# A change to a kernel

A Trainium2 kernel in raw Bass. Each change is traced through the code before it is run; then its result is given, and at the end why.

## The inputs

From the reference program:

~~~python
kernel_name = 'mk_adaln_ffn_d2_seqx_r4_bd91c2'
~~~

The reference program's inputs, by name, type and shape:

~~~text
x: float32 [128, 64, 1024]
cond_128: float32 [128, 128]
fside_S_0: float32 [64]
L0_cond_W0: float32 [128, 128]
L0_cond_b0: float32 [128]
L0_cond_W1: float32 [128, 128]
L0_cond_b1: float32 [128]
L0_cond_W2: float32 [128, 8]
L0_cond_b2: float32 [8]
L0_cond_weight: float32 [8, 64, 64, 1]
L0_cond_bias_k: float32 [8, 64]
L0_ffn_W_base: float32 [1024, 1024]
L0_ffn_b_base: float32 [1024]
L0_ffn_W_gate: float32 [8, 1024]
L0_ffn_W_thr: float32 [1, 1024]
L0_ffn_b_thr: float32 [1]
L0_ffn_A: float32 [8, 16, 1024]
L0_ffn_B: float32 [8, 1024, 16]
L1_cond_weight: float32 [64, 16, 9]
L1_cond_c_weight: float32 [64, 128]
L1_ffn_gate_w: float32 [8, 1024]
L1_ffn_base_w: float32 [1024, 1024]
L1_ffn_base_b: float32 [1024]
L1_ffn_lora_A: float32 [8, 16, 1024]
L1_ffn_lora_B: float32 [8, 1024, 16]
~~~

## The kernel

This version passes the check below. Parts that the changes do not touch are left out, as marked.

~~~python
import concourse.bass as bass
from concourse import mybir
from contextlib import ExitStack
F32 = mybir.dt.float32
F32R = mybir.dt.float32r
U32 = mybir.dt.uint32
ALU = mybir.AluOpType
ACT = mybir.ActivationFunctionType
AX = mybir.AxisListType
P = 128
C = 64
H = 1024
KT = H // P
HB = 512
E_, R_ = 8, 16
ER = E_ * R_
NAG = (ER + E_ + 2, ER + E_)
G, GC = 4, 16
TAPS, PAD = 9, 4
BR = 8
Q = H // BR
EIGHTHS = ((0, 3), (3, 6), (6, 8))
BANK0 = tuple(a * H // BR for a, _ in EIGHTHS)
UP_EIGHTHS = (0, 1, 2, 6, 3, 4, 5, 7)
BANKN = tuple((b - a) * H // BR for a, b in EIGHTHS)
NW = H + NAG[0]
BG = P // GC
QP = Q + 1
XW = BG * QP
MODES = 8
MIX_AFTER = (0, 1, 2, 3)
MIX_AFTER_FIRST = (1, 3, 4, 5)
TURN_AFTER, UP_AFTER = 4, 5
PIECES = 4
NC = 4
CH = H // NC
def bcast(ap, axis, n):
    v = ap.unsqueeze(axis)
    shape = list(v.shape)
    shape[axis] = n
    return v.broadcast_to(shape)
def build(nc, x, condw, condr, mixw, l0w, l0b, l0B, convw, l1w, l1b, l1B, out):
    NT = x.shape[0]
    STEPS = NT // P
    x1 = nc.dram_tensor("x1_scratch", [NT, H], F32).ap()
    rows = nc.dram_tensor("row_scratch", [2, STEPS, P], F32).ap()
    atts = nc.dram_tensor("att_scratch", [2, STEPS, MODES], F32).ap()
    with ExitStack() as ctx:
        def sb(name, shape, dt=F32):
            return ctx.enter_context(nc.sbuf_tensor(name, shape, dt))
        def sem(name):
            return ctx.enter_context(nc.semaphore(name))
        stage = sb("stage", [P, KT, NW])
        Whi, Wlo = sb("Whi", [P, KT, NW], F32R), sb("Wlo", [P, KT, NW], F32R)
        Bhi, Blo = sb("Bhi", [P, 2, H], F32R), sb("Blo", [P, 2, H], F32R)
        CT = sb("CT", [P, G, 2, 2, P], F32R)
        bias = sb("bias", [P, H])
        Xraw = sb("Xraw", [P, 2, XW])
        Xhi, Xlo = sb("Xhi", [P, XW], F32R), sb("Xlo", [P, XW], F32R)
        Y = sb("Y", [P, H])
        Yhi, Ylo = sb("Yhi", [P, 2, H], F32R), sb("Ylo", [P, 2, H], F32R)
        res = sb("res", [P, 2, H])
        outb = sb("outb", [P, 2, H])
        row = sb("row", [P, 2, P])
        attb = sb("attb", [P, STEPS, MODES])
        mixT = sb("mixT", [P, MODES, C])
        prod = sb("prod", [P, MODES, C])
        agg = sb("agg", [P, C])
        M = sb("M", [P, 2, P], F32R)
        ag = sb("ag", [P, NAG[0]])
# ... lines 71 to 82 left out
        psB = ctx.enter_context(nc.psum_tensor("psB", [P, 6, HB], F32))
        psT = ctx.enter_context(nc.psum_tensor("psT", [P, 2, HB], F32))
        psG, psW = psB[:, 0, :], psB[:, 1, :]
        def turned(par):
            return psB[:, 3 * par + 2, BANKN[2]:BANKN[2] + P]
# ... lines 88 to 102 left out
        craw = flat[:, H:H + G * 2 * P].rearrange("p (g w n) -> p g w n", g=G, w=2)
# ... lines 104 to 107 left out
        l1s_in, conv_zero, conv_in = sem("l1s_in"), sem("conv_zero"), sem("conv_in")
# ... lines 109 to 112 left out
        s_hi, s_lo, s_loP = sem("s_hi"), sem("s_lo"), sem("s_loP")
        base_tile = sem("base_tile")
        x_loaded = [sem(f"x_loaded{p}") for p in range(2)]
        g_loaded = [sem(f"g_loaded{p}") for p in range(2)]
        r_loaded = [sem(f"r_loaded{p}") for p in range(2)]
        row_loaded = [sem(f"row_loaded{p}") for p in range(2)]
        stored = [sem(f"stored{p}") for p in range(2)]
        pad_zero = sem("pad_zero")
        x_hi, x_lo = sem("x_hi"), sem("x_lo")
        prod_ready, agg_ready, m_hi, m_lo = sem("prod_ready"), sem("agg_ready"), sem("m_hi"), sem("m_lo")
        mixed, y_part, y_chunk, yhi_half, ylo_half = sem("mixed"), sem("y_part"), sem("y_chunk"), sem("yhi_half"), sem("ylo_half")
# ... lines 124 to 128 left out
        res_ready, rest_added, o_done = sem("res_ready"), sem("rest_added"), sem("o_done")
        def as_f32(ap):
            return ap.bitcast(F32)
        def run(eng, step):
            def layer(n):
                return n // STEPS if 0 <= n < 2 * STEPS else None
            def peeled(n):
                step(n // 2, n % 2, *(layer(n + d) for d in (-1, 0, 1, 2)))
            for lay in range(2):
                first = lay * STEPS
                peeled(first)
                peeled(first + 1)
                with eng.Fori(first // 2 + 1, (first + STEPS) // 2 - 1) as j:
                    step(j, 0, lay, lay, lay, lay)
                    step(j, 1, lay, lay, lay, lay)
                peeled(first + STEPS - 2)
                peeled(first + STEPS - 1)
        def before(j, par):
            return (j, 0) if par else (j - 1, 1)
        def after(j, par):
            return (j + 1, 0) if par else (j, 1)
        block = ctx.enter_context(nc.Block())
        @block.sync
        def _(sp):
            def load_x(j, par, layer):
                n = 2 * j + par
                if layer == 0:
                    sp.dma_start(Xraw[:, par, 0:H], x[bass.ds(n * P, P), :]).then_inc(x_loaded[par], 16)
                else:
                    dst = Xraw[:, par, :].rearrange("p (b q) -> p b q", b=BG)
                    m = n - STEPS
                    src = x1[bass.ds(m * P, P), :].rearrange("(b i) (r q) -> r i b q", b=BG, r=BR)
                    for r in range(BR):
                        first = 1 if r < PAD else 0
                        sp.dma_start(dst[r * GC:(r + 1) * GC, :, first:first + Q], src[(r + PAD) % BR])\
                            .then_inc(g_loaded[par], 16)
                sp.dma_start(row[:, par, :], rows[layer, bass.ds(n - layer * STEPS, 1), :].rearrange("a t -> (a t)")
                             .partition_broadcast(P)).then_inc(row_loaded[par], 16)
            sp.dma_start(conds, condw).then_inc(cond_in, 16)
            sp.dma_start(Xraw[:, 0, 0:H], x[0:P, :]).then_inc(x_loaded[0], 16)
            def load_w(ks):
                for k in ks:
                    sp.dma_start(stage[:, k, 0:NW - 1], l0w[k * P:(k + 1) * P, :]).then_inc(w_in[k], 16)
# ... lines 172 to 184 left out
            for par in range(2):
                sp.dma_start(row[:, par, :], rows[0, par, :].partition_broadcast(P)).then_inc(row_loaded[par], 16)
            load_w(range(3, 5))
            sp.dma_start(Xraw[:, 1, 0:H], x[P:2 * P, :]).then_inc(x_loaded[1], 16)
            load_w(range(5, KT))
            sp.dma_start(b0raw, l0B).then_inc(b0_in, 16)
            sp.dma_start(bias[:, :], l0b.partition_broadcast(P)).then_inc(bias_in, 16)
            def step(j, par, lay0, lay, lay1, lay2):
                n = 2 * j + par
                if lay2 is not None:
                    sp.wait_ge(x_hi, n + 1)
                    sp.wait_ge(x_lo, n + 1)
                    if lay == 0:
                        sp.wait_ge(res_ready, n + 1)
                    sp.wait_ge(y_chunk, NC * n + NC)
                    if lay2 == 1:
                        if lay == 0:
                            sp.wait_ge(pad_zero, par + 1)
                        sp.wait_ge(stored[par], 16 * (j - STEPS // 2 + 2))
                    load_x(j + 1, par, lay2)
                if lay == 0 and isinstance(j, int) and n == 0:
# ... lines 206 to 209 left out
                    sp.wait_ge(conv_zero, 1)
                    for r in range(BR):
                        to = craw[r * GC:(r + 1) * GC, :, :, :].rearrange("p g w (t o) -> p g w t o", o=GC)
                        sp.dma_start(to[:, :, 0, 0:r + 1, :], convw[:, :, BR - r:BR + 1, :]).then_inc(conv_in, 16)
                        sp.dma_start(to[:, :, 1, r:BR, :], convw[:, :, 0:BR - r, :]).then_inc(conv_in, 16)
                if isinstance(j, int) and n == STEPS - 1:
                    sp.dma_start(bias[:, :], l1b.partition_broadcast(P)).then_inc(bias_in, 16)
                if lay0 is not None:
                    store(*before(j, par), lay0)
                if isinstance(j, int) and n in (1, STEPS - 2):
                    if n > 1:
                        sp.wait_ge(s_hi, 3)
                        sp.wait_ge(s_loP, 2)
                    for k in range(0, KT // 2) if n == 1 else range(KT // 2, KT):
                        sp.dma_start(stage[:, k, 0:H + NAG[1]], l1w.rearrange("(p k) n -> p k n", p=P)[:, k, :])\
                            .then_inc(w_in[k], 16)
                if lay1 == 1:
                    sp.dma_start(res[:, 1 - par, :], x1[bass.ds((n + 1 - STEPS) * P, P), :])\
                        .then_inc(r_loaded[1 - par], 16)
            def store(j, par, layer):
                n = 2 * j + par
                sp.wait_ge(o_done, n + 1)
                to = x1 if layer == 0 else out
                sp.dma_start(to[bass.ds((n - layer * STEPS) * P, P), :], outb[:, par, :]).then_inc(stored[par], 16)
            run(sp, step)
            store(STEPS - 1, 1, 1)
# ... lines 236 to 238 left out
        def _(pool):
# ... lines 240 to 243 left out
            for e in range(E_):
                last = pool.memset(iota[:, e:e + 1], float(e))
            last.then_inc(consts, 1)
            pool.memset(as_f32(M[:, :, :]), 0.0)
            pool.memset(stage[:, :, NW - 1:NW], 0.0).then_inc(consts, 1)
            def split_lo(k, layer):
                pool.wait_ge(w_hi, KT * layer + k + 1)
                w = H + NAG[layer]
                pool.tensor_tensor(Wlo[:, k, 0:w], stage[:, k, 0:w], as_f32(Whi[:, k, 0:w]), ALU.subtract)\
                    .then_inc(w_loP, 1)
            def low_x(j, par, layer):
                n = 2 * j + par
                w = (H if layer == 0 else XW) // PIECES
                pool.wait_ge(x_hi, n + 1)
                for i in range(PIECES):
                    piece = slice(i * w, (i + 1) * w)
                    last = pool.tensor_tensor(Xlo[:, piece], Xraw[:, par, piece], as_f32(Xhi[:, piece]), ALU.subtract)
                last.then_inc(x_lo, 1)
            low_x(0, 0, 0)
            for k in range(1, KT // 2, 2):
# ... lines 264 to 268 left out
            def residual(j, par, layer):
                n = 2 * j + par
                if layer == 0:
# ... lines 272 to 274 left out
                    for i in range(PIECES):
                        r = slice(i * BR // PIECES, (i + 1) * BR // PIECES)
                        last = pool.tensor_tensor(res[:, par, :].rearrange("p (r q) -> p r q", r=BR)[:, r, :],
                                                  Xraw[:, par, 0:H].rearrange("p (q r) -> p r q", r=BR)[:, r, :],
                                                  bias[:, :].rearrange("p (r q) -> p r q", r=BR)[:, r, :], ALU.add)
                    last.then_inc(res_ready, 1)
                else:
                    if isinstance(j, int) and n == STEPS:
                        pool.wait_ge(bias_in, 32)
                    pool.wait_ge(r_loaded[par], 16 * (j - STEPS // 2 + 1))
                    for i in range(PIECES):
                        piece = slice(i * H // PIECES, (i + 1) * H // PIECES)
                        last = pool.tensor_tensor(res[:, par, piece], res[:, par, piece], bias[:, piece], ALU.add)
                    last.then_inc(res_ready, 1)
            residual(0, 0, 0)
            def step(j, par, lay0, lay, lay1, lay2):
                n = 2 * j + par
                if isinstance(j, int) and n == 0:
                    pool.wait_ge(w_hi, KT)
                    pool.wait_ge(w_lo, KT // 2)
                    pool.wait_ge(w_loP, KT // 2)
                    pool.memset(craw, 0.0).then_inc(conv_zero, 1)
                if isinstance(j, int) and n in (STEPS - 2, STEPS - 1):
                    pool.wait_ge(x_hi, n + 1)
                    pool.wait_ge(x_lo, n + 1)
                    pool.wait_ge(res_ready, n + 1)
                    v = Xraw[:, par, :].rearrange("p (b q) -> p b q", b=BG)
                    pool.memset(v[:, :, 0:QP:Q], 0.0).then_inc(pad_zero, 1)
                if isinstance(j, int) and n == STEPS - 1:
                    for k in range(1, KT - 2, 2):
                        split_lo(k, 1)
# ... lines 306 to 311 left out
                if isinstance(j, int) and n == 1:
                    pool.wait_ge(s_hi, 2)
                    pool.tensor_tensor(Blo[:, 1, :], b1raw, as_f32(Bhi[:, 1, :]), ALU.subtract).then_inc(s_loP, 1)
                    pool.wait_ge(s_hi, 3)
                    pool.tensor_tensor(CT[:, :, :, 1, :], craw, as_f32(CT[:, :, :, 0, :]), ALU.subtract)\
                        .then_inc(s_loP, 1)
            run(pool, step)
        @block.scalar
        def _(act):
            act.dma_start(condrs, condr.partition_broadcast(P)).then_inc(condr_in, 16)
            for a in range(2):
                act.dma_start(mixT[a * C:(a + 1) * C, :, :], mixw).then_inc(mix_in, 16)
            def high_x(j, par, layer):
                n = 2 * j + par
                if layer == 0:
                    act.wait_ge(x_loaded[par], 16 * (j + 1))
                    w = H
                else:
                    act.wait_ge(g_loaded[par], 16 * BR * (j - STEPS // 2 + 1))
                    w = XW
                if not (isinstance(n, int) and n == 0):
                    act.wait_ge(mixed, NC * n)
                nc.scalar.copy(Xhi[:, 0:w], Xraw[:, par, 0:w]).then_inc(x_hi, 1)
            def high_m(n):
                act.wait_ge(agg_ready, n + 1)
                nc.scalar.copy(M[0:C, 0, 0:C], agg[0:C, :])
                nc.scalar.copy(M[C:P, 0, C:P], agg[C:P, :]).then_inc(m_hi, 1)
            def split_y(j, par, layer, halves):
                n = 2 * j + par
                if 0 in halves and not (isinstance(j, int) and j == 0):
                    act.wait_ge(base_done, n - 1)
                for h in halves:
                    act.wait_ge(y_chunk, NC * n + (2 * h + 2 if layer == 0 else NC))
                    nc.scalar.copy(Yhi[:, par, h * HB:(h + 1) * HB], Y[:, h * HB:(h + 1) * HB])\
                        .then_inc(yhi_half, 1)
            def split_w(k, layer):
                act.wait_ge(w_in[k], 16 * (layer + 1))
                if layer:
                    if k < KT - 1:
                        act.wait_ge(base_tile, k + 1)
                    else:
                        act.wait_ge(base_done, STEPS)
                w = H + NAG[layer]
                nc.scalar.copy(Whi[:, k, 0:w], stage[:, k, 0:w]).then_inc(w_hi, 1)
            act.wait_ge(mm_cond, 1)
            nc.scalar.activation(h0, psG[:, 0:P], ACT.Gelu, bias=b0s).then_inc(act_cond, 1)
            act.wait_ge(mm_cond, 3)
            nc.scalar.activation(h1, psW[:, 0:P], ACT.Gelu, bias=b1s).then_inc(act_cond, 1)
            high_x(0, 0, 0)
            act.wait_ge(dve_cond, 2)
            for a in range(2):
                nc.scalar.activation(ex[:, a, :], lg[:, a, :], ACT.Exp, bias=nmx2[:, a:a + 1],
                                     accum_out=sum2[:, a:a + 1]).then_inc(act_cond, 1)
            act.wait_ge(consts, 3)
            for k in range(2):
                split_w(k, 0)
# ... lines 368 to 373 left out
            for k in range(KT // 2, KT):
                split_w(k, 0)
            act.wait_ge(b0_in, 16)
            nc.scalar.copy(Bhi[:, 0, :], b0raw).then_inc(s_hi, 1)
            def step(j, par, lay0, lay, lay1, lay2):
                n = 2 * j + par
                last_of_0 = isinstance(j, int) and n == STEPS - 1
                if lay0 is not None:
                    weigh(*before(j, par), lay0)
                if last_of_0:
                    for k in range(KT // 2):
                        split_w(k, 1)
                if lay1 is not None:
                    split_y(*after(j, par), lay1, range(0, 1))
                if lay2 is not None and not last_of_0:
                    high_x(j + 1, par, lay2)
                if lay0 is not None:
                    high_ht(*before(j, par))
                if lay1 is not None:
                    split_y(*after(j, par), lay1, range(1, 2))
# ... lines 394 to 399 left out
                if isinstance(j, int) and n == 1:
                    act.wait_ge(l1s_in, 16)
                    nc.scalar.copy(Bhi[:, 1, :], b1raw).then_inc(s_hi, 1)
                    act.wait_ge(conv_in, 16 * 2 * BR)
                    nc.scalar.copy(CT[:, :, :, 0, :], craw).then_inc(s_hi, 1)
                if isinstance(j, int) and n == STEPS - 1:
                    for k in range(KT - 2, KT):
                        split_w(k, 1)
            def weigh(j, par, layer):
                n = 2 * j + par
                if layer == 0:
                    act.wait_ge(nmax_ready, n + 1)
                    nc.scalar.activation(eg, ag[:, ER:ER + E_], ACT.Exp, bias=nmax, accum_out=den[:, 0:1])
                    nc.scalar.activation(texp, ag[:, ER + E_:ER + E_ + 1], ACT.Exp, bias=nbthr, scale=-1.0)\
                        .then_inc(exp_ready, 1)
                else:
                    act.wait_ge(diff_ready, n - STEPS + 1)
                    nc.scalar.activation(e2, diff, ACT.Exp).then_inc(exp2_ready, 1)
            def high_ht(j, par):
                n = 2 * j + par
                act.wait_ge(tr_done, n + 1)
                nc.scalar.copy(HThi[:, :], turned(par)).then_inc(ht_hi, 1)
            run(act, step)
            weigh(STEPS - 1, 1, 1)
            high_ht(STEPS - 1, 1)
        @block.vector
        def _(dve):
            def mixing_matrix(n):
                nc.vector.tensor_tensor(prod[:, :, :], mixT[:, :, :], bcast(attv(n), 2, C), ALU.mult)\
                    .then_inc(prod_ready, 1)
                dve.wait_ge(prod_ready, n + 1)
                if not (isinstance(n, int) and n == 0):
                    dve.wait_ge(m_hi, n)
                nc.vector.tensor_reduce(agg[:, :], prod[:, :, :].rearrange("p k o -> p o k"), AX.X, ALU.add)\
                    .then_inc(agg_ready, 1)
            def low_m(n):
                dve.wait_ge(agg_ready, n + 1)
                dve.wait_ge(m_hi, n + 1)
                nc.vector.tensor_tensor(M[0:C, 1, 0:C], agg[0:C, :], as_f32(M[0:C, 0, 0:C]), ALU.subtract)
                nc.vector.tensor_tensor(M[C:P, 1, C:P], agg[C:P, :], as_f32(M[C:P, 0, C:P]), ALU.subtract)\
                    .then_inc(m_lo, 1)
            def attv(n):
                if isinstance(n, int):
                    return attb[:, n, :]
                return attb[:, bass.ds(n, 1), :].rearrange("p a k -> p (a k)")
            def evacuate_y(j, par, layer, chunks):
                n = 2 * j + par
                if 0 in chunks:
                    dve.wait_ge(row_loaded[par], 16 * (j + 1))
                for c in chunks:
                    h = c // 2
                    dve.wait_ge(mixed, NC * n + c + 1)
                    if not (isinstance(n, int) and n == 0):
                        dve.wait_ge(yhi_half, 2 * n + (h - 1 if layer == 0 else 0))
                    bank = psT[:, c % 2, :].rearrange("p (b s n) -> p b s n", b=2, s=2)
                    if layer == 0:
                        y = Y[:, c * CH:(c + 1) * CH].rearrange("p (b n) -> p b n", b=2)
                        add = bcast(row[:, par, :], 1, 2)
                        parts = (bank[:, :, 0, :], bank[:, :, 1, :])
                    else:
                        y = Y[:, :].rearrange("p (t b o) -> p b t o", t=BR, b=BG)[:, 2 * c:2 * c + 2]
                        add = bcast(row[:, par, c * 2 * GC:(c + 1) * 2 * GC].rearrange("p (b o) -> p b o", b=2), 2, BR)
                        parts = tuple(bank[:, :, s, :].rearrange("p b (t o) -> p b t o", t=BR) for s in range(2))
                    nc.vector.tensor_tensor(y, parts[0], add, ALU.add).then_inc(y_part, 1)
                    dve.wait_ge(y_part, NC * n + c + 1)
                    nc.vector.tensor_tensor(y, parts[1], y, ALU.add).then_inc(y_chunk, 1)
            def split_y(j, par, layer, halves):
                n = 2 * j + par
                for h in halves:
                    dve.wait_ge(y_chunk, NC * n + (2 * h + 2 if layer == 0 else NC))
                    dve.wait_ge(yhi_half, 2 * n + h + 1)
                    nc.vector.tensor_tensor(Ylo[:, par, h * HB:(h + 1) * HB], Y[:, h * HB:(h + 1) * HB],
                                            as_f32(Yhi[:, par, h * HB:(h + 1) * HB]), ALU.subtract)\
                        .then_inc(ylo_half, 1)
            def split_w(k, layer):
                dve.wait_ge(w_hi, KT * layer + k + 1)
                w = H + NAG[layer]
                nc.vector.tensor_tensor(Wlo[:, k, 0:w], stage[:, k, 0:w], as_f32(Whi[:, k, 0:w]), ALU.subtract)\
                    .then_inc(w_lo, 1)
            def add_rest(j, par):
                n = 2 * j + par
                r0, r1 = EIGHTHS[2]
                rest = res[:, par, r0 * Q:r1 * Q]
                dve.wait_ge(res_ready, n + 1)
                nc.vector.tensor_tensor(rest, psB[:, 3 * par + 2, 0:BANKN[2]], rest, ALU.add).then_inc(rest_added, 1)
            def emit(j, par, layer):
                n = 2 * j + par
                dve.wait_ge(up_done, n + 1)
                dve.wait_ge(rest_added, n + 1)
                if not (isinstance(j, int) and j == 0):
                    dve.wait_ge(stored[par], 16 * j)
                to = outb[:, par, :].rearrange("p (r q) -> p r q" if layer == 0 else "p (q r) -> p r q", r=BR)
                for b, (r0, r1) in enumerate(EIGHTHS):
                    if b < 2:
                        product = psB[:, 3 * par + b, 0:BANKN[b]].rearrange("p (r q) -> p r q", q=Q)
                    else:
                        product = psB[:, 3 * par:3 * par + 2, BANKN[0]:HB]
                    last = nc.vector.tensor_tensor(
                        to[:, r0:r1, :], product,
                        res[:, par, :].rearrange("p (r q) -> p r q", r=BR)[:, r0:r1, :], ALU.add)
                last.then_inc(o_done, 1)
            dve.wait_ge(condr_in, 16)
            dve.wait_ge(mm_cond, 4)
            nc.vector.tensor_tensor(lg, psG[0:STEPS, 128:144].rearrange("p (a k) -> p a k", a=2),
                                    bcast(b2s[:, 0:E_], 1, 2), ALU.add).then_inc(dve_cond, 1)
            dve.wait_ge(dve_cond, 1)
            nc.vector.tensor_reduce(nmx2, lg, AX.X, ALU.max, negate=True).then_inc(dve_cond, 1)
            dve.wait_ge(act_cond, 4)
            nc.vector.reciprocal(rec2, sum2).then_inc(dve_cond, 1)
# ... lines 509 to 574 left out
            def weigh(j, par, layer):
                n = 2 * j + par
                w = NAG[layer]
                bank = psB[:, 3 * par + 2, BANKN[2]:BANKN[2] + w]
                dve.wait_ge(base_done, n + 1)
                nc.vector.tensor_copy(ag[:, 0:w], bank).then_inc(ag_copied, 1)
                (gates0 if layer == 0 else gates1)(j, par, bank[:, ER:ER + E_]).then_inc(wts_ready, 1)
                dve.wait_ge(wts_ready, n + 1)
                dve.wait_ge(ag_copied, n + 1)
                if not (isinstance(n, int) and n == 0):
                    dve.wait_ge(tr_done, n)
                nc.vector.tensor_tensor(hw[:, :].rearrange("p (e r) -> p e r", e=E_),
                                        ag[:, 0:ER].rearrange("p (e r) -> p e r", e=E_),
                                        bcast(wts, 2, R_), ALU.mult).then_inc(hw_ready, 1)
            def low_ht(j, par):
                n = 2 * j + par
                dve.wait_ge(ht_hi, n + 1)
                nc.vector.tensor_tensor(HTlo[:, :], turned(par), as_f32(HThi[:, :]), ALU.subtract).then_inc(ht_lo, 1)
            def step(j, par, lay0, lay, lay1, lay2):
                n = 2 * j + par
# ... lines 595 to 610 left out
                    split_w(2, 1)
                if lay1 == 0:
                    split_y(*after(j, par), lay1, range(0, 1))
                if lay1 is not None:
                    evacuate_y(*after(j, par), lay1, range(3, NC))
                if lay1 == 1:
                    split_y(*after(j, par), lay1, range(0, 1))
                if lay0 is not None:
                    low_ht(*before(j, par))
                    add_rest(*before(j, par))
                if lay1 is not None:
                    split_y(*after(j, par), lay1, range(1, 2))
                if lay2 == 0:
                    low_m(n + 2)
                if last_of_0:
                    split_w(4, 1)
                if lay0 is not None:
                    emit(*before(j, par), lay0)
            run(dve, step)
            weigh(STEPS - 1, 1, 1)
            low_ht(STEPS - 1, 1)
            add_rest(STEPS - 1, 1)
            emit(STEPS - 1, 1, 1)
        @block.tensor
        def _(pe):
            mm = nc.tensor.matmul
            def mix(j, par, layer, c):
                n = 2 * j + par
                if c == 0:
                    pe.wait_ge(x_hi, n + 1)
                    pe.wait_ge(x_lo, n + 1)
                    if layer == 0:
                        pe.wait_ge(m_hi, n + 1)
                        pe.wait_ge(m_lo, n + 1)
                    elif isinstance(j, int) and n == STEPS:
                        pe.wait_ge(s_hi, 3)
                        pe.wait_ge(s_loP, 2)
                if not (isinstance(n, int) and n == 0 and c < 2):
                    pe.wait_ge(y_chunk, NC * n + c - 1)
                for t in range(2):
                    to = psT[:, c % 2, t * 2 * P:(t + 1) * 2 * P]
                    k = 2 * c + t
                    if layer == 0:
                        xs = slice(k * P, (k + 1) * P)
                        mm(to, Xhi[:, xs], M[:, :, :].rearrange("p s n -> p (s n)"), start=True, stop=False)
                        last = mm(to[:, 0:P], Xlo[:, xs], M[:, 0, :], start=False, stop=True)
                    else:
                        g = k % G
                        for w in range(2):
                            xs = slice(k * QP + w, k * QP + w + Q)
                            mm(to, Xhi[:, xs], CT[:, g, w, :, :].rearrange("p s n -> p (s n)"),
                               start=(w == 0), stop=False)
                            last = mm(to[:, 0:P], Xlo[:, xs], CT[:, g, w, 0, :], start=False, stop=(w == 1))
                last.then_inc(mixed, 1)
            def base(j, par, layer, k):
                n = 2 * j + par
                if k % (KT // 2) == 0:
                    pe.wait_ge(yhi_half, 2 * n + 1 + 2 * k // KT)
                    pe.wait_ge(ylo_half, 2 * n + 1 + 2 * k // KT)
                if k == 0 and not (isinstance(j, int) and j == 0):
                    pe.wait_ge(o_done, n - 1)
                if isinstance(j, int) and n in (0, STEPS):
                    pe.wait_ge(w_hi, KT * layer + k + 1)
                    pe.wait_ge(w_loP if k % 2 else w_lo, KT // 2 * layer + k // 2 + 1)
                yh, yl = Yhi[:, par, k * P:(k + 1) * P], Ylo[:, par, k * P:(k + 1) * P]
                for y, w in ((yh, Whi), (yh, Wlo), (yl, Whi)):
                    for b in range(3):
                        cols = BANKN[b] + (NAG[layer] if b == 2 else 0)
                        last = mm(psB[:, 3 * par + b, 0:cols], y, w[:, k, BANK0[b]:BANK0[b] + cols],
                                  start=(k == 0 and y is yh and w is Whi), stop=(b == 2 and k == KT - 1 and y is yl))
                if isinstance(j, int) and n == STEPS - 1 and k < KT - 1:
                    last.then_inc(base_tile, 1)
                if k == KT - 1:
                    last.then_inc(base_done, 1)
            def turn(j, par):
                n = 2 * j + par
                pe.wait_ge(hw_ready, n + 1)
                if isinstance(n, int) and n == 0:
                    pe.wait_ge(consts, 1)
                mm(turned(par), hw[:, :], ident[:, :], start=True, stop=True, is_transpose=True).then_inc(tr_done, 1)
            def up(j, par, layer):
                n = 2 * j + par
                if isinstance(n, int) and n == 0:
                    pe.wait_ge(s_hi, 1)
                    pe.wait_ge(s_lo, 1)
                pe.wait_ge(ht_hi, n + 1)
                pe.wait_ge(ht_lo, n + 1)
                for y, w in ((HThi, Bhi), (HThi, Blo), (HTlo, Bhi)):
                    for b in range(2):
# ... lines 700 to 720 left out
            def step(j, par, lay0, lay, lay1, lay2):
                mix_after = MIX_AFTER_FIRST if isinstance(j, int) and j == 0 and par == 0 else MIX_AFTER
                for k in range(KT):
                    base(j, par, lay, k)
                    if k == TURN_AFTER and lay0 is not None:
                        turn(*before(j, par))
                    if k in mix_after and lay1 is not None:
                        mix(*after(j, par), lay1, mix_after.index(k))
                    if k == UP_AFTER and lay0 is not None:
                        up(*before(j, par), lay0)
# ... lines 731 to 733 left out
_OUT = ((128, 64, 1024), "float32")
def kernel(**inputs):
# ... lines 736 to 739 left out
    def rq(w):
        return w.reshape(*w.shape[:-1], Q, BR).swapaxes(-1, -2).reshape(w.shape)
    def up(w):
        return rq(w).reshape(ER, BR, Q)[:, UP_EIGHTHS, :].reshape(ER, H)
# ... lines 744 to 762 left out
    for name, v in arrays.items():
        v = np.ascontiguousarray(v)
        feeds[f"in_{name}"] = v
        args.append(nc.dram_tensor(f"in_{name}", v.shape, mybir.dt.from_np(v.dtype), kind="ExternalInput").ap())
    out = nc.dram_tensor("out", (a["x"].shape[0] * C, H), F32, kind="ExternalOutput").ap()
# ... lines 768 to 771 left out
~~~

## The check

Each version is built for the chip and then run in the instruction-level simulator with its race detector on. The run must end, and the outputs must be finite and agree with the reference within bounds. A version can fail by a data race, a semaphore race, a deadlock, NaN or inf, wrong values, a read of memory that it has not written, or a refusal by the build. The simulator fills memory that was never written with NaN and refuses most reads of bytes that still belong to an earlier tile.

## Change 1, to the kernel above

~~~diff
--- before.py
+++ after.py
@@ -16,7 +16,7 @@
 ER = E_ * R_
 NAG = (ER + E_ + 2, ER + E_)
 G, GC = 4, 16
-TAPS, PAD = 9, 4
+TAPS, REACH = 9, 4
 BR = 8
 Q = H // BR
 EIGHTHS = ((0, 3), (3, 6), (6, 8))
@@ -25,8 +25,7 @@
 BANKN = tuple((b - a) * H // BR for a, b in EIGHTHS)
 NW = H + NAG[0]
 BG = P // GC
-QP = Q + 1
-XW = BG * QP
+HALF_B = BG // 2
 MODES = 8
 MIX_AFTER = (0, 1, 2, 3)
 MIX_AFTER_FIRST = (1, 3, 4, 5)
@@ -54,17 +53,19 @@
         Whi, Wlo = sb("Whi", [P, KT, NW], F32R), sb("Wlo", [P, KT, NW], F32R)
         Bhi, Blo = sb("Bhi", [P, 2, H], F32R), sb("Blo", [P, 2, H], F32R)
         CT = sb("CT", [P, G, 2, 2, P], F32R)
+        shifted = sb("shifted", [P, 2, BR, HALF_B * GC])
         bias = sb("bias", [P, H])
-        Xraw = sb("Xraw", [P, 2, XW])
-        Xhi, Xlo = sb("Xhi", [P, XW], F32R), sb("Xlo", [P, XW], F32R)
+        Xraw = sb("Xraw", [P, 2, H])
+        Xhi, Xlo = sb("Xhi", [P, H], F32R), sb("Xlo", [P, H], F32R)
         Y = sb("Y", [P, H])
         Yhi, Ylo = sb("Yhi", [P, 2, H], F32R), sb("Ylo", [P, 2, H], F32R)
         res = sb("res", [P, 2, H])
         outb = sb("outb", [P, 2, H])
         row = sb("row", [P, 2, P])
         attb = sb("attb", [P, STEPS, MODES])
-        mixT = sb("mixT", [P, MODES, C])
-        prod = sb("prod", [P, MODES, C])
+        mixbuf = sb("mixbuf", [P, 2, MODES * C])
+        mixT, prod = (mixbuf[:, i, :].rearrange("p (k o) -> p k o", k=MODES) for i in range(2))
+        side = mixbuf[:, :, :].rearrange("p h (t n) -> p h t n", t=BR)
         agg = sb("agg", [P, C])
         M = sb("M", [P, 2, P], F32R)
         ag = sb("ag", [P, NAG[0]])
@@ -117,7 +118,7 @@
         r_loaded = [sem(f"r_loaded{p}") for p in range(2)]
         row_loaded = [sem(f"row_loaded{p}") for p in range(2)]
         stored = [sem(f"stored{p}") for p in range(2)]
-        pad_zero = sem("pad_zero")
+        side_zero, side_out, side_in, y_sum = sem("side_zero"), sem("side_out"), sem("side_in"), sem("y_sum")
         x_hi, x_lo = sem("x_hi"), sem("x_lo")
         prod_ready, agg_ready, m_hi, m_lo = sem("prod_ready"), sem("agg_ready"), sem("m_hi"), sem("m_lo")
         mixed, y_part, y_chunk, yhi_half, ylo_half = sem("mixed"), sem("y_part"), sem("y_chunk"), sem("yhi_half"), sem("ylo_half")
@@ -129,6 +130,10 @@
         res_ready, rest_added, o_done = sem("res_ready"), sem("rest_added"), sem("o_done")
         def as_f32(ap):
             return ap.bitcast(F32)
+        def y_half(ap, layer, h):
+            if layer == 0:
+                return ap[:, h * HB:(h + 1) * HB]
+            return ap.rearrange("p (t n) -> p t n", t=BR)[:, :, h * HALF_B * GC:(h + 1) * HALF_B * GC]
         def run(eng, step):
             def layer(n):
                 return n // STEPS if 0 <= n < 2 * STEPS else None
@@ -159,9 +164,7 @@
                     m = n - STEPS
                     src = x1[bass.ds(m * P, P), :].rearrange("(b i) (r q) -> r i b q", b=BG, r=BR)
                     for r in range(BR):
-                        first = 1 if r < PAD else 0
-                        sp.dma_start(dst[r * GC:(r + 1) * GC, :, first:first + Q], src[(r + PAD) % BR])\
-                            .then_inc(g_loaded[par], 16)
+                        sp.dma_start(dst[r * GC:(r + 1) * GC, :, :], src[r]).then_inc(g_loaded[par], 16)
                 sp.dma_start(row[:, par, :], rows[layer, bass.ds(n - layer * STEPS, 1), :].rearrange("a t -> (a t)")
                              .partition_broadcast(P)).then_inc(row_loaded[par], 16)
             sp.dma_start(conds, condw).then_inc(cond_in, 16)
@@ -198,8 +201,6 @@
                         sp.wait_ge(res_ready, n + 1)
                     sp.wait_ge(y_chunk, NC * n + NC)
                     if lay2 == 1:
-                        if lay == 0:
-                            sp.wait_ge(pad_zero, par + 1)
                         sp.wait_ge(stored[par], 16 * (j - STEPS // 2 + 2))
                     load_x(j + 1, par, lay2)
                 if lay == 0 and isinstance(j, int) and n == 0:
@@ -210,10 +211,19 @@
                     sp.wait_ge(conv_zero, 1)
                     for r in range(BR):
                         to = craw[r * GC:(r + 1) * GC, :, :, :].rearrange("p g w (t o) -> p g w t o", o=GC)
-                        sp.dma_start(to[:, :, 0, 0:r + 1, :], convw[:, :, BR - r:BR + 1, :]).then_inc(conv_in, 16)
-                        sp.dma_start(to[:, :, 1, r:BR, :], convw[:, :, 0:BR - r, :]).then_inc(conv_in, 16)
+                        t0, t1 = max(0, r - REACH), min(BR, r + REACH + 1)
+                        u0 = t0 + REACH - r
+                        sp.dma_start(to[:, :, 0, t0:t1, :], convw[:, :, u0:u0 + t1 - t0, :]).then_inc(conv_in, 16)
+                        if r < REACH:
+                            t0, t1, u0 = r + REACH, BR, 0
+                        else:
+                            t0, t1, u0 = 0, r - REACH + 1, BR + REACH - r
+                        sp.dma_start(to[:, :, 1, t0:t1, :], convw[:, :, u0:u0 + t1 - t0, :]).then_inc(conv_in, 16)
                 if isinstance(j, int) and n == STEPS - 1:
                     sp.dma_start(bias[:, :], l1b.partition_broadcast(P)).then_inc(bias_in, 16)
+                if lay1 == 1:
+                    for h in range(2):
+                        shift(*after(j, par), h)
                 if lay0 is not None:
                     store(*before(j, par), lay0)
                 if isinstance(j, int) and n in (1, STEPS - 2):
@@ -226,6 +236,15 @@
                 if lay1 == 1:
                     sp.dma_start(res[:, 1 - par, :], x1[bass.ds((n + 1 - STEPS) * P, P), :])\
                         .then_inc(r_loaded[1 - par], 16)
+            def shift(j, par, h):
+                m = 2 * j + par - STEPS
+                sp.wait_ge(side_out, NC * m + 2 * h + 2)
+                if isinstance(m, int) and m == 0:
+                    sp.wait_ge(side_zero, 1)
+                else:
+                    sp.wait_ge(y_sum, 2 * m + h - 1)
+                sp.dma_start(shifted[1:P, h, 0:REACH, :], side[0:P - 1, h, 0:REACH, :]).then_inc(side_in, 16)
+                sp.dma_start(shifted[0:P - 1, h, REACH:BR, :], side[1:P, h, REACH:BR, :]).then_inc(side_in, 16)
             def store(j, par, layer):
                 n = 2 * j + par
                 sp.wait_ge(o_done, n + 1)
@@ -246,6 +265,7 @@
             last.then_inc(consts, 1)
             pool.memset(as_f32(M[:, :, :]), 0.0)
             pool.memset(stage[:, :, NW - 1:NW], 0.0).then_inc(consts, 1)
+            pool.memset(shifted[:, :, :, :], 0.0).then_inc(side_zero, 1)
             def split_lo(k, layer):
                 pool.wait_ge(w_hi, KT * layer + k + 1)
                 w = H + NAG[layer]
@@ -253,7 +273,7 @@
                     .then_inc(w_loP, 1)
             def low_x(j, par, layer):
                 n = 2 * j + par
-                w = (H if layer == 0 else XW) // PIECES
+                w = H // PIECES
                 pool.wait_ge(x_hi, n + 1)
                 for i in range(PIECES):
                     piece = slice(i * w, (i + 1) * w)
@@ -294,12 +314,6 @@
                     pool.wait_ge(w_lo, KT // 2)
                     pool.wait_ge(w_loP, KT // 2)
                     pool.memset(craw, 0.0).then_inc(conv_zero, 1)
-                if isinstance(j, int) and n in (STEPS - 2, STEPS - 1):
-                    pool.wait_ge(x_hi, n + 1)
-                    pool.wait_ge(x_lo, n + 1)
-                    pool.wait_ge(res_ready, n + 1)
-                    v = Xraw[:, par, :].rearrange("p (b q) -> p b q", b=BG)
-                    pool.memset(v[:, :, 0:QP:Q], 0.0).then_inc(pad_zero, 1)
                 if isinstance(j, int) and n == STEPS - 1:
                     for k in range(1, KT - 2, 2):
                         split_lo(k, 1)
@@ -313,7 +327,7 @@
                     pool.wait_ge(s_hi, 2)
                     pool.tensor_tensor(Blo[:, 1, :], b1raw, as_f32(Bhi[:, 1, :]), ALU.subtract).then_inc(s_loP, 1)
                     pool.wait_ge(s_hi, 3)
-                    pool.tensor_tensor(CT[:, :, :, 1, :], craw, as_f32(CT[:, :, :, 0, :]), ALU.subtract)\
+                    pool.tensor_tensor(CT[:, :, 1, :, :], craw, as_f32(CT[:, :, 0, :, :]), ALU.subtract)\
                         .then_inc(s_loP, 1)
             run(pool, step)
         @block.scalar
@@ -325,13 +339,11 @@
                 n = 2 * j + par
                 if layer == 0:
                     act.wait_ge(x_loaded[par], 16 * (j + 1))
-                    w = H
                 else:
                     act.wait_ge(g_loaded[par], 16 * BR * (j - STEPS // 2 + 1))
-                    w = XW
                 if not (isinstance(n, int) and n == 0):
                     act.wait_ge(mixed, NC * n)
-                nc.scalar.copy(Xhi[:, 0:w], Xraw[:, par, 0:w]).then_inc(x_hi, 1)
+                nc.scalar.copy(Xhi[:, :], Xraw[:, par, :]).then_inc(x_hi, 1)
             def high_m(n):
                 act.wait_ge(agg_ready, n + 1)
                 nc.scalar.copy(M[0:C, 0, 0:C], agg[0:C, :])
@@ -341,9 +353,22 @@
                 if 0 in halves and not (isinstance(j, int) and j == 0):
                     act.wait_ge(base_done, n - 1)
                 for h in halves:
-                    act.wait_ge(y_chunk, NC * n + (2 * h + 2 if layer == 0 else NC))
-                    nc.scalar.copy(Yhi[:, par, h * HB:(h + 1) * HB], Y[:, h * HB:(h + 1) * HB])\
-                        .then_inc(yhi_half, 1)
+                    if layer == 0:
+                        act.wait_ge(y_chunk, NC * n + 2 * h + 2)
+                    else:
+                        act.wait_ge(y_sum, 2 * (n - STEPS) + h + 1)
+                    nc.scalar.copy(y_half(Yhi[:, par, :], layer, h), y_half(Y[:, :], layer, h)).then_inc(yhi_half, 1)
+            def copy_side(j, par, c):
+                m = 2 * j + par - STEPS
+                act.wait_ge(mixed, NC * (m + STEPS) + c + 1)
+                if isinstance(m, int) and m == 0:
+                    act.wait_ge(agg_ready, STEPS)
+                else:
+                    act.wait_ge(side_in, 64 * m + 32 * (c // 2) - 32)
+                bank = psT[:, c % 2, :].rearrange("p (b s t o) -> p b s t o", b=2, s=2, t=BR)
+                to = side[:, c // 2, :, :].rearrange("p t (b o) -> p b t o", b=HALF_B)
+                b = 2 * (c % 2)
+                nc.scalar.copy(to[:, b:b + 2], bank[:, :, 1]).then_inc(side_out, 1)
             def split_w(k, layer):
                 act.wait_ge(w_in[k], 16 * (layer + 1))
                 if layer:
@@ -380,14 +405,18 @@
                 last_of_0 = isinstance(j, int) and n == STEPS - 1
                 if lay0 is not None:
                     weigh(*before(j, par), lay0)
-                if last_of_0:
-                    for k in range(KT // 2):
-                        split_w(k, 1)
+                for c in range(NC):
+                    if last_of_0:
+                        split_w(c, 1)
+                    if lay1 == 1:
+                        copy_side(*after(j, par), c)
                 if lay1 is not None:
                     split_y(*after(j, par), lay1, range(0, 1))
+                if lay1 == 1 and lay0 is not None:
+                    high_ht(*before(j, par))
                 if lay2 is not None and not last_of_0:
                     high_x(j + 1, par, lay2)
-                if lay0 is not None:
+                if lay1 != 1 and lay0 is not None:
                     high_ht(*before(j, par))
                 if lay1 is not None:
                     split_y(*after(j, par), lay1, range(1, 2))
@@ -401,7 +430,7 @@
                     act.wait_ge(l1s_in, 16)
                     nc.scalar.copy(Bhi[:, 1, :], b1raw).then_inc(s_hi, 1)
                     act.wait_ge(conv_in, 16 * 2 * BR)
-                    nc.scalar.copy(CT[:, :, :, 0, :], craw).then_inc(s_hi, 1)
+                    nc.scalar.copy(CT[:, :, 0, :, :], craw).then_inc(s_hi, 1)
                 if isinstance(j, int) and n == STEPS - 1:
                     for k in range(KT - 2, KT):
                         split_w(k, 1)
@@ -425,12 +454,12 @@
         @block.vector
         def _(dve):
             def mixing_matrix(n):
-                nc.vector.tensor_tensor(prod[:, :, :], mixT[:, :, :], bcast(attv(n), 2, C), ALU.mult)\
+                nc.vector.tensor_tensor(prod, mixT, bcast(attv(n), 2, C), ALU.mult)\
                     .then_inc(prod_ready, 1)
                 dve.wait_ge(prod_ready, n + 1)
                 if not (isinstance(n, int) and n == 0):
                     dve.wait_ge(m_hi, n)
-                nc.vector.tensor_reduce(agg[:, :], prod[:, :, :].rearrange("p k o -> p o k"), AX.X, ALU.add)\
+                nc.vector.tensor_reduce(agg[:, :], prod.rearrange("p k o -> p o k"), AX.X, ALU.add)\
                     .then_inc(agg_ready, 1)
             def low_m(n):
                 dve.wait_ge(agg_ready, n + 1)
@@ -451,26 +480,29 @@
                     dve.wait_ge(mixed, NC * n + c + 1)
                     if not (isinstance(n, int) and n == 0):
                         dve.wait_ge(yhi_half, 2 * n + (h - 1 if layer == 0 else 0))
-                    bank = psT[:, c % 2, :].rearrange("p (b s n) -> p b s n", b=2, s=2)
                     if layer == 0:
+                        bank = psT[:, c % 2, :].rearrange("p (b s n) -> p b s n", b=2, s=2)
                         y = Y[:, c * CH:(c + 1) * CH].rearrange("p (b n) -> p b n", b=2)
-                        add = bcast(row[:, par, :], 1, 2)
-                        parts = (bank[:, :, 0, :], bank[:, :, 1, :])
+                        nc.vector.tensor_tensor(y, bank[:, :, 0, :], bcast(row[:, par, :], 1, 2), ALU.add).then_inc(y_part, 1)
+                        dve.wait_ge(y_part, NC * n + c + 1)
+                        nc.vector.tensor_tensor(y, bank[:, :, 1, :], y, ALU.add).then_inc(y_chunk, 1)
                     else:
+                        bank = psT[:, c % 2, :].rearrange("p (b s t o) -> p b s t o", b=2, s=2, t=BR)
                         y = Y[:, :].rearrange("p (t b o) -> p b t o", t=BR, b=BG)[:, 2 * c:2 * c + 2]
                         add = bcast(row[:, par, c * 2 * GC:(c + 1) * 2 * GC].rearrange("p (b o) -> p b o", b=2), 2, BR)
-                        parts = tuple(bank[:, :, s, :].rearrange("p b (t o) -> p b t o", t=BR) for s in range(2))
-                    nc.vector.tensor_tensor(y, parts[0], add, ALU.add).then_inc(y_part, 1)
-                    dve.wait_ge(y_part, NC * n + c + 1)
-                    nc.vector.tensor_tensor(y, parts[1], y, ALU.add).then_inc(y_chunk, 1)
+                        nc.vector.tensor_tensor(y, bank[:, :, 0], add, ALU.add).then_inc(y_chunk, 1)
+            def add_shifted(j, par, h):
+                m = 2 * j + par - STEPS
+                dve.wait_ge(side_in, 64 * m + 32 * h + 32)
+                dve.wait_ge(y_chunk, NC * (m + STEPS) + 2 * h + 2)
+                y = y_half(Y[:, :], 1, h)
+                nc.vector.tensor_tensor(y, shifted[:, h, :, :], y, ALU.add).then_inc(y_sum, 1)
             def split_y(j, par, layer, halves):
                 n = 2 * j + par
                 for h in halves:
-                    dve.wait_ge(y_chunk, NC * n + (2 * h + 2 if layer == 0 else NC))
                     dve.wait_ge(yhi_half, 2 * n + h + 1)
-                    nc.vector.tensor_tensor(Ylo[:, par, h * HB:(h + 1) * HB], Y[:, h * HB:(h + 1) * HB],
-                                            as_f32(Yhi[:, par, h * HB:(h + 1) * HB]), ALU.subtract)\
-                        .then_inc(ylo_half, 1)
+                    nc.vector.tensor_tensor(y_half(Ylo[:, par, :], layer, h), y_half(Y[:, :], layer, h),
+                                            as_f32(y_half(Yhi[:, par, :], layer, h)), ALU.subtract).then_inc(ylo_half, 1)
             def split_w(k, layer):
                 dve.wait_ge(w_hi, KT * layer + k + 1)
                 w = H + NAG[layer]
@@ -611,6 +643,8 @@
                     split_w(2, 1)
                 if lay1 == 0:
                     split_y(*after(j, par), lay1, range(0, 1))
+                if lay1 == 1:
+                    add_shifted(*after(j, par), 0)
                 if lay1 is not None:
                     evacuate_y(*after(j, par), lay1, range(3, NC))
                 if lay1 == 1:
@@ -618,14 +652,18 @@
                 if lay0 is not None:
                     low_ht(*before(j, par))
                     add_rest(*before(j, par))
-                if lay1 is not None:
+                if lay1 == 0:
                     split_y(*after(j, par), lay1, range(1, 2))
+                if lay1 == 1:
+                    add_shifted(*after(j, par), 1)
                 if lay2 == 0:
                     low_m(n + 2)
                 if last_of_0:
                     split_w(4, 1)
                 if lay0 is not None:
                     emit(*before(j, par), lay0)
+                if lay1 == 1:
+                    split_y(*after(j, par), lay1, range(1, 2))
             run(dve, step)
             weigh(STEPS - 1, 1, 1)
             low_ht(STEPS - 1, 1)
@@ -647,26 +685,29 @@
                         pe.wait_ge(s_loP, 2)
                 if not (isinstance(n, int) and n == 0 and c < 2):
                     pe.wait_ge(y_chunk, NC * n + c - 1)
+                if layer == 1 and not (isinstance(j, int) and n == STEPS and c < 2):
+                    pe.wait_ge(side_out, NC * (n - STEPS) + c - 1)
                 for t in range(2):
                     to = psT[:, c % 2, t * 2 * P:(t + 1) * 2 * P]
                     k = 2 * c + t
+                    xs = slice(k * P, (k + 1) * P)
                     if layer == 0:
-                        xs = slice(k * P, (k + 1) * P)
                         mm(to, Xhi[:, xs], M[:, :, :].rearrange("p s n -> p (s n)"), start=True, stop=False)
                         last = mm(to[:, 0:P], Xlo[:, xs], M[:, 0, :], start=False, stop=True)
                     else:
-                        g = k % G
-                        for w in range(2):
-                            xs = slice(k * QP + w, k * QP + w + Q)
-                            mm(to, Xhi[:, xs], CT[:, g, w, :, :].rearrange("p s n -> p (s n)"),
-                               start=(w == 0), stop=False)
-                            last = mm(to[:, 0:P], Xlo[:, xs], CT[:, g, w, 0, :], start=False, stop=(w == 1))
+                        hi, lo = (CT[:, k % G, s, :, :].rearrange("p w n -> p (w n)") for s in range(2))
+                        mm(to, Xhi[:, xs], hi, start=True, stop=False)
+                        mm(to, Xhi[:, xs], lo, start=False, stop=False)
+                        last = mm(to, Xlo[:, xs], hi, start=False, stop=True)
                 last.then_inc(mixed, 1)
             def base(j, par, layer, k):
                 n = 2 * j + par
-                if k % (KT // 2) == 0:
+                if layer == 0 and k % (KT // 2) == 0:
                     pe.wait_ge(yhi_half, 2 * n + 1 + 2 * k // KT)
                     pe.wait_ge(ylo_half, 2 * n + 1 + 2 * k // KT)
+                if layer == 1 and k == 0:
+                    pe.wait_ge(yhi_half, 2 * n + 2)
+                    pe.wait_ge(ylo_half, 2 * n + 2)
                 if k == 0 and not (isinstance(j, int) and j == 0):
                     pe.wait_ge(o_done, n - 1)
                 if isinstance(j, int) and n in (0, STEPS):
~~~

### Trace

1. The diff, in order.
   - `PAD` becomes `REACH`. `QP`, `XW` go and `HALF_B` = 4 comes.
   - `shifted` [P,2,8,64] is new. `Xraw`, `Xhi`, `Xlo` shrink to H. `mixT`, `prod` become halves of `mixbuf`, and `side` views the same bytes.
   - `pad_zero` is replaced by `side_zero`, `side_out`, `side_in`, `y_sum`. `y_half` is new.
   - Sync: the gather is unshifted, the pad wait goes, tap DMAs are re-indexed, and `shift` is added.
   - Pool: `shifted` is zeroed, the pad memset goes, and CT lo changes index.
   - Scalar: full-width `high_x`, `split_y` on `y_sum`, `copy_side` from psT, and `high_ht` moved.
   - Vector: one-add evacuation in layer 1, `add_shifted`, and `split_y` reordered.
   - Tensor: three matmuls per k, a `side_out` wait, and a changed `base` wait.

2. Constants: NT = 128·64 = 8192, STEPS = 64, BG = 8, Q = 128. SBUF growth is 4096 − 128 = 3968 bytes per partition. The printed buffers after the change add to 206568 bytes against about 212992 usable. Lines 71 to 82 hold further tensors, so the full total cannot be formed. No refusal follows from what is printed.

3. Are the taps right? The old w=0 line at group r holds source position 8q+r−4 and takes tap 8−r+t, so tap = 4 + output − source. New w=0 uses `u0 = t0 + REACH - r`, giving tap 4+t−r: r=0 covers t 0..4 with taps 4..8, r=4 covers t 0..7 with taps 0..7, r=7 covers t 3..7 with taps 0..4. New w=1, r=0: t 4..7, taps 0..3, so the source lies in row q+1. With r=7: t 0..3, taps 5..8, source in row q−1. `shifted[1:P, h, 0:REACH, :]` takes side row q−1 and `shifted[0:P - 1, h, REACH:BR, :]` takes row q+1. These agree. The two edge strips never written by DMA are zeroed by the new memset, and `side_zero` is waited on first. There are still 16 DMAs on `conv_in`, matching 16·2·8.

4. Matmul layout: CT is now [g, s, w, n], so `hi` and `lo` are 256 columns each. The first has `start=True` over 256 columns of the bank and two accumulate. The second t clears bits only after the first t is complete. The evacuation view (b s t o) = 2·2·8·16 = 512 matches. `copy_side` and `y` both have [P,2,8,16]. Values close.

5. Does `side` trample `mixT` or `prod`? The m = 0 copies do `act.wait_ge(agg_ready, STEPS)`, the 64th reduction, after which neither is read. For m > 0, `side_in` ≥ 64m + 32(c//2) − 32 is meant to mean shift (m−1, h) is done. At m=1, c=0 it is 32; at c=2, 64.

6. Is reuse of `shifted` ordered? `shift(m,h)` waits `y_sum` ≥ 2m+h−1, and `add_shifted(m−1,h)` is increment 2(m−1)+h+1, the same number. It closes at m=1: 1 and 2; at m=63: 125 and 126.

7. Is there a cycle? At n=63 Scalar does `split_w(0,1)`, `copy_side` c=0, and so on; `split_w(2,1)` needs base k=2, which PE issues before mix c=2, itself waiting `side_out` ≥ 1. Mix c=3 needs `y_chunk` two chunks in and `side_out` ≥ 2, both earlier. `split_y` half 0 needs `y_sum`, which needs half 0's DMAs, already issuable. Vector's emit precedes its last `split_y`, and `high_ht` precedes `high_x`. No cycle appears in printed lines; part of Vector's `step` is left out.

8. Y and row: Vector's `split_y` dropped its `y_chunk` wait, but `yhi_half` comes from Scalar after `y_chunk` or `y_sum`, so it is transitive. `base` in layer 1 waits both halves before k=0, needed because each half now touches every k. `y_part` is waited on only in layer 0.

9. psT readers: `copy_side` waits `mixed` NC·n+c+1 and copies `bank[:, :, 1]`; `evacuate_y` waits the same count and reads `bank[:, :, 0]`. Does anything order Scalar's read against Vector's read of one bank? No wait between them is printed. The Trainium skill's PSUM page says any two engines on one bank and quadrant collide, reads against reads included. On the chip this is a fault if they overlap, and overlap depends on when each engine reaches its instruction. Both only read, on different bytes, so as a plain memory race it is empty. PE's rewrite waits for both `y_chunk` and `side_out`, which covers write after read.

10. Does `side_in` identify its DMAs? In one step the sync queue runs `for h in range(2): shift(*after(j, par), h)`. Take m=0. `shift(0,0)` waits `side_out` ≥ 2 and issues two DMAs, +32 in all. `shift(0,1)` waits `side_out` ≥ 4 and `side_zero` ≥ 1 and issues two more on the same semaphore. Vector's `add_shifted(0,0)` waits `side_in` ≥ 32.

11. Could `side_out` ≥ 4 imply that half 0's DMAs landed? The fourth copy needs mix c=3, which needs `y_chunk` of chunks 0 and 1 and `side_out` ≥ 2. None of those depends on `side_in` of this m; at m=0 the copies wait on `agg_ready` instead. At m=10, `copy_side` c=2 waits 640, only the previous m's total, and `shift(10,1)` waits `y_sum` ≥ 20, again the previous m. So half 1's DMAs may be in flight while half 0's are.

12. Then 32 can be reached by 16 from one half-0 DMA and 16 from one half-1 DMA, or by smaller shares. The DMA page of the Trainium skill says completion is not FIFO per issuing engine, and that two in-flight DMAs on one semaphore can pass an intermediate wait early. The two DMAs within one half are harmless only where the full count is waited for. `add_shifted(m,0)` waits 64m+32 out of 64m+64 possible, so it can read `shifted[:, 0]` before it lands. `copy_side` at m+1, c=0 waits for 64m+32 and has the same defect against `side`. Other load semaphores such as `x_loaded` and `stored` are split by parity, and their next DMA is gated.

13. Weighing. The ambiguous `side_in` wait is a property of the ordering itself, present from m=0 on every schedule. The unordered two-engine read of one psT bank is earlier in the program but depends on overlap, and is second. The taps, counts and aliases close. The forecast is a semaphore race on `side_in`, with a PSUM bank conflict as the nearest alternative.

Verdict before the run: it fails with a semaphore race (chance of passing: 22 in 100).

### Result

The version failed with a data race.

~~~text
PsumBankConflict: PSUM bank conflict (core 0): DVE READ(psT) and the earlier Activation READ(psT) both use PSUM bank 6, partitions 0-31, and nothing orders them: the earlier instruction is Activation instruction #529 and engine DVE is only synchronized with Activation instructions through #527.
Prior Instruction I-914 : ACT TensorCopy wait:S[agg_ready]>=64 out=[dt.float32@mixbuf_set:[[1024, 128], [16, 2], [64, 8], [1, 16]]] in=[dt.float32@psT_set+128:[[1024, 128], [256, 2], [1, 128]]]  update:S[side_out]++1
Current Instruction I-1643 : DVE TensorTensor wait:S[yhi_half]>=128 out=[dt.float32@Y_set:[[1024, 128], [16, 2], [128, 8], [1, 16]]] in=[dt.float32@psT_set:[[1024, 128], [256, 2], [1, 128]], dt.float32@row_set:[[256, 128], [16, 2], [0, 8], [1, 16]]] op=AluOpType.add  update:S[y_chunk]++1
~~~

## Trying a fix

Step 9: bank 6 is `psT`'s c = 0, read by `copy_side` (I-914) and `evacuate_y` (I-1643). A repair must order them; Scalar waiting for the chunk's `y_chunk` avoids depending on Vector's left-out lines. Step 12's `side_in` race needs one semaphore per half.

~~~diff
--- before.py
+++ after.py
@@ -119,5 +119,6 @@
         row_loaded = [sem(f"row_loaded{p}") for p in range(2)]
         stored = [sem(f"stored{p}") for p in range(2)]
-        side_zero, side_out, side_in, y_sum = sem("side_zero"), sem("side_out"), sem("side_in"), sem("y_sum")
+        side_zero, side_out, y_sum = sem("side_zero"), sem("side_out"), sem("y_sum")
+        side_in = [sem(f"side_in{h}") for h in range(2)]
         x_hi, x_lo = sem("x_hi"), sem("x_lo")
         prod_ready, agg_ready, m_hi, m_lo = sem("prod_ready"), sem("agg_ready"), sem("m_hi"), sem("m_lo")
@@ -244,6 +245,6 @@
                 else:
                     sp.wait_ge(y_sum, 2 * m + h - 1)
-                sp.dma_start(shifted[1:P, h, 0:REACH, :], side[0:P - 1, h, 0:REACH, :]).then_inc(side_in, 16)
-                sp.dma_start(shifted[0:P - 1, h, REACH:BR, :], side[1:P, h, REACH:BR, :]).then_inc(side_in, 16)
+                sp.dma_start(shifted[1:P, h, 0:REACH, :], side[0:P - 1, h, 0:REACH, :]).then_inc(side_in[h], 16)
+                sp.dma_start(shifted[0:P - 1, h, REACH:BR, :], side[1:P, h, REACH:BR, :]).then_inc(side_in[h], 16)
             def store(j, par, layer):
                 n = 2 * j + par
@@ -361,9 +362,9 @@
             def copy_side(j, par, c):
                 m = 2 * j + par - STEPS
-                act.wait_ge(mixed, NC * (m + STEPS) + c + 1)
+                act.wait_ge(y_chunk, NC * (m + STEPS) + c + 1)
                 if isinstance(m, int) and m == 0:
                     act.wait_ge(agg_ready, STEPS)
                 else:
-                    act.wait_ge(side_in, 64 * m + 32 * (c // 2) - 32)
+                    act.wait_ge(side_in[c // 2], 32 * m)
                 bank = psT[:, c % 2, :].rearrange("p (b s t o) -> p b s t o", b=2, s=2, t=BR)
                 to = side[:, c // 2, :, :].rearrange("p t (b o) -> p b t o", b=HALF_B)
@@ -494,5 +495,5 @@
             def add_shifted(j, par, h):
                 m = 2 * j + par - STEPS
-                dve.wait_ge(side_in, 64 * m + 32 * h + 32)
+                dve.wait_ge(side_in[h], 32 * m + 32)
                 dve.wait_ge(y_chunk, NC * (m + STEPS) + 2 * h + 2)
                 y = y_half(Y[:, :], 1, h)
~~~

Vector's read now precedes Scalar's, and `y_chunk` already follows `mixed`; PE's next write still waits for both. Each half's `side_in` gains 32 per tile, and its next DMAs follow both readers. The new risk is a cycle: chunk 3 waits behind `add_shifted` of half 0, which needs only copies 0 and 1, so none appears. Left-out lines and a fault hidden behind the early stop remain the larger doubts. Chance of passing: 84 in 100.

The patched version passed the check.

The passing run confirms the patch as a whole; it was not run on a chip. The `y_chunk` hunk cures the conflict and gives up the overlap of the two readers. "Needs one semaphore per half" is false: that hunk already holds copy c=3 behind `add_shifted` of half 0, so the `side_in` hunks are spare and untested alone. "Avoids depending on Vector's left-out lines" is false as to a cycle: the early `evacuate_y` calls stand there, and the side copies now wait for them, so only the passing run shows that no deadlock follows.

## Why change 1 failed

The deciding rule is in the Trainium skill's PSUM page and the message: two engines on one bank and quadrant must be ordered, reads against reads included. Before the change, in the printed lines, Vector alone read `psT`, in `evacuate_y`. A chip would be harmed whenever the reads overlap: the page reports `PSUM_COLLISION` and mostly wrong data for colliding reads. That overlap was not run.

The trace in hindsight. Step 9 found the exact pair and the rule. It then called the pair empty "as a plain memory race" and a fault only on overlap, and step 13 ranked it second. The missing order is fixed in the code from the first layer-1 chunk. Vector's `yhi_half` wait does count Scalar's work, but only copies of the tile before.

Step 13 also called the `side_in` race present on every schedule. It comes later, after four side copies. By the code it looks real in the failing version, though not run: of its own tile's events, `copy_side` c=3 waited only for `mixed`. The patched version lacks it for two reasons, either of them enough. Each half has its own semaphore, and c=3 waits for `y_chunk`, while Vector evacuates chunk 3 only after `add_shifted(*after(j, par), 0)` has met its `side_in` wait.

Step 12's claim about `copy_side` at m+1 does not hold, because Scalar's earlier `split_y` of half 1 already waited for `y_sum` ≥ 2m+2, and that add follows Vector's wait for the full `side_in` count, 64m+64.

To carry over. When a change gives a second engine an access to a PSUM bank in the same 32-partition quadrant, check that waits order the two accesses, directly or through a chain. Two waits on the same matmul count alone leave them unordered, and disjoint columns or read-only access do not excuse it.
